# A change to a kernel

A Trainium2 kernel in Tile for eight cores. Each change is traced through the code before it is run; then its result is given, and at the end why.

## The inputs

From the reference program:

~~~python
kernel_name = 'mk_audio_tower_d1_tok_audfeat1024_r4_acee5c'
~~~

The reference program's inputs, by name, type and shape, before any split over the cores:

~~~text
x: bfloat16 [128, 125, 256]
L0_tok_Wv: bfloat16 [256, 256]
L0_tok_bv: bfloat16 [256]
L0_tok_Wo: bfloat16 [256, 256]
L0_tok_bo: bfloat16 [256]
L0_tok_decay_w: bfloat16 [32]
L0_attn_log_dt: bfloat16 [256]
L0_attn_log_A_real: bfloat16 [256, 32]
L0_attn_A_imag: bfloat16 [256, 32]
L0_attn_C: bfloat16 [256, 32, 2]
L0_attn_D: bfloat16 [256]
L0_ffn_rW1: bfloat16 [256, 1024]
L0_ffn_rb1: bfloat16 [1024]
L0_ffn_rW2: bfloat16 [1024, 1024]
L0_ffn_rb2: bfloat16 [1024]
L0_ffn_rW3: bfloat16 [1024, 8]
L0_ffn_rb3: bfloat16 [8]
L0_ffn_eW1: bfloat16 [8, 256, 1024]
L0_ffn_eb1: bfloat16 [8, 1024]
L0_ffn_eW2: bfloat16 [8, 1024, 256]
L0_ffn_eb2: bfloat16 [8, 256]
~~~

## The kernel

This version passes the check below.

~~~python
import math
from contextlib import ExitStack
import numpy as np
import concourse.bass as bass
from concourse import mybir
from concourse.libnrt import PhysicalAddress, get_dma_mask_from_physical, logical_to_physical_core_id
F32 = mybir.dt.float32
F16 = mybir.dt.float16
BF16 = mybir.dt.bfloat16
ALU = mybir.AluOpType
ACT = mybir.ActivationFunctionType
AX = mybir.AxisListType
T_IN = 125
T = 126
D = 256
NB = 16
E = 8
CAP = 19
H = 1024
GB = 4
NG = NB // GB
GT = GB * T
SL = E * CAP
MAGIC = 12582912.0
TWO_PI = 6.2831850
KSC = 512.0
def input_shard_spec():
    ax = ("core_a", "core_b", "hbm")
    return {
        "x": (ax, None, None),
        "L0_attn_log_dt": (ax,),
        "L0_attn_log_A_real": (ax, None),
        "L0_attn_A_imag": (ax, None),
        "L0_attn_C": (ax, None, None),
        "L0_attn_D": (ax,),
    }
ENG = 8
def _route(arm):
    rank = arm.logical % 8
    first = arm.logical - rank
    phys = [logical_to_physical_core_id(first + r, arm.node_id_4, trn_type="TRN2") for r in (rank, 0)]
    free = get_dma_mask_from_physical(phys[0], phys[1])
    mine = [e for e in range(16) if free >> e & 1][:ENG]
    assert len(mine) == ENG
    pa = PhysicalAddress.from_phys(phys[1])
    return rank, pa, sum(1 << e for e in mine)
def _consts():
    f = np.arange(T) + 0.5
    ang = 2 * np.pi * np.outer(np.arange(T), f) / (2 * T)
    fc, fs = np.cos(ang), -np.sin(ang)
    c16 = np.zeros((128, 2 * 128 + 5 * T), np.float16)
    c16[:, 0:128] = np.eye(128)
    c16[:T, 128:128 + T] = np.triu(np.ones((T, T)), 1)
    c16[:T, 256:] = np.concatenate([fc, fs, fc.T, fs.T, -fc.T], axis=1)
    cf = np.zeros((128, 32 + 128), np.float32)
    cf[:, 0:19] = np.arange(CAP) - 1000.0
    cf[:, 19] = -0.5
    cf[:, 20] = math.pi / 2
    for q in range(4):
        cf[32 * q:32 * q + 32, 24 + q] = 1.0
    cf[:, 32:] = np.arange(128)
    return c16, cf
def kernel(tc, ins, outs):
    nc = tc.nc
    out = outs[0]
    import ml_dtypes
    bf = ml_dtypes.bfloat16
    c16_np, cf_np = _consts()
    c_f16 = nc.inline_tensor(c16_np, name="c_f16")
    c_bf = nc.inline_tensor(np.eye(128).astype(bf), name="c_bf")
    c_f = nc.inline_tensor(cf_np, name="c_f")
    c_z = nc.inline_tensor(np.zeros((16 * D,), bf), name="c_z")
    x = ins["x"]
    g_ = lambda k: ins["L0_" + k]
    V = nc.vector
    mult, add, sub = ALU.mult, ALU.add, ALU.subtract
    with (
        tc.sbuf_pool(name="cst", bufs=1) as cp,
        tc.sbuf_pool(name="wrk", bufs=2) as wp,
        tc.psum_pool(name="ps", bufs=1) as pp,
        tc.tile_pool(name="dr", bufs=1, space=bass.MemoryType.DRAM) as dp,
        ExitStack() as late_stack,
    ):
        ph_stack = ExitStack()
        ph = ph_stack.enter_context(tc.sbuf_pool(name="ph", bufs=1))
        def se_ps(shape, dt=F32, name="se"):
            return pp.tile(shape, dt, name=name, tag="se", bufs=4)
        def mm_ps(shape, dt=F32, name="mm"):
            return pp.tile(shape, dt, name=name, tag="mm", bufs=3)
        def tp_ps(shape, dt, name="tp"):
            return pp.tile(shape, dt, name=name, tag="tp", bufs=1)
        ld = nc.sync.dma_start
        la = ph.tile([128, 8], BF16, name="la")
        ldt = ph.tile([128, 32], BF16, name="ldt")
        ai = ph.tile([128, 8], BF16, name="ai")
        cc_ = ph.tile([128, 8, 2], BF16, name="cc_")
        cfs = cp.tile([128, 32 + 128], F32, name="cfs")
        wbuf = dp.tile([288], BF16, name="wbuf")
        wb = wbuf[:]
        w_in = g_("tok_decay_w")
        flat = lambda k, off, dims: bass.AP(g_(k), off, dims)
        zs = c_z[0:125]
        wo = ph.tile([128, 2, D], BF16, name="wo")
        wv = ph.tile([128, 2, D], BF16, name="wv")
        idb = cp.tile([128, 128], BF16, name="idb")
        wt = cp.tile([T_IN, T], BF16, name="wt")
        wtr = ph.tile([T_IN, T], BF16, name="wtr")
        x_sb = ph.tile([T_IN, NB, D], BF16, name="x_sb")
        c16 = cp.tile([128, 256 + 5 * T], F16, name="c16")
        idh = c16[:, 0:128]
        ustr = c16[:, 128:256]
        dft = [c16[:T, 256 + i * T:256 + (i + 1) * T] for i in range(5)]
        rows = ph.tile([1, 640], BF16, name="rows")
        bvc = ph.tile([128, 2], BF16, name="bvc")
        brow = ph.tile([96, 128], BF16, name="brow")
        ld(ldt[:], flat("attn_log_dt", 0, [[0, 128], [1, 32]]))
        nc.scalar.dma_start(la[:], flat("attn_log_A_real", 0, [[1, 128], [128, 8]]))
        ld(cfs[:], c_f[:, :])
        nc.scalar.dma_start(ai[:], flat("attn_A_imag", 0, [[1, 128], [128, 8]]))
        ld(bass.AP(wb.tensor, wb.offset, [[157, 2], [1, 125]]), bass.AP(zs.tensor, 0, [[125, 2], [1, 125]]))
        ld(wbuf[125:157], w_in[:])
        ld(idb[:], c_bf[:, :])
        ld(wo[:], g_("tok_Wo")[:, :].rearrange("(a p) k -> p a k", p=128))
        ld(wv[:], g_("tok_Wv")[:, :].rearrange("(a p) d -> p a d", p=128))
        ld(x_sb[:, 0:GB], x[0:GB].rearrange("b t d -> t b d"))
        ld(cc_[:], flat("attn_C", 0, [[2, 128], [256, 8], [1, 2]]))
        ld(wtr[:], bass.AP(wb.tensor, wb.offset + 32, [[1, T_IN], [1, T]]))
        ld(c16[:], c_f16[:, :])
        ld(rows[:, 0:256], g_("tok_bo")[:].unsqueeze(0))
        ld(rows[:, 512:544], w_in[:].unsqueeze(0))
        ld(bvc[:], g_("tok_bv")[:].rearrange("(a p) -> p a", p=128))
        ld(rows[:, 256:288], g_("attn_D")[:].unsqueeze(0))
        for g in range(1, NG):
            ld(x_sb[:, g * GB:(g + 1) * GB], x[g * GB:(g + 1) * GB].rearrange("b t d -> t b d"))
        ld(rows[:, 544:552], g_("ffn_rb3")[:].unsqueeze(0))
        ld(brow[0:8], g_("ffn_rb1")[:].rearrange("(m p) -> m p", p=128))
        ld(brow[8:16], g_("ffn_rb2")[:].rearrange("(m p) -> m p", p=128))
        ld(brow[16:80], g_("ffn_eb1")[:, :].rearrange("e (m p) -> (e m) p", p=128))
        ld(brow[80:96], g_("ffn_eb2")[:, :].rearrange("e (m p) -> (e m) p", p=128))
        rw1 = cp.tile([128, 2, H], BF16, name="rw1")
        ld(rw1[:], g_("ffn_rW1")[:, :].rearrange("(k p) h -> p k h", p=128))
        rw2 = cp.tile([128, 8, H], BF16, name="rw2")
        rw3 = cp.tile([128, 8, E], BF16, name="rw3")
        ew1 = cp.tile([128, E, 2, H], BF16, name="ew1")
        ew2 = cp.tile([128, E, 8, D], BF16, name="ew2")
        def load_big():
            V.tensor_copy(rw2[0:1, 0, 0:1], ksl[0:1, 0:1])
            for k in range(8):
                ld(rw2[:, k], g_("ffn_rW2")[k * 128:(k + 1) * 128, :])
            ld(rw3[:], g_("ffn_rW3")[:, :].rearrange("(k p) e -> p k e", p=128))
            for e in range(E):
                ld(ew1[:, e], g_("ffn_eW1")[e].rearrange("(k p) h -> p k h", p=128))
                ld(ew2[:, e], g_("ffn_eW2")[e].rearrange("(k p) d -> p k d", p=128))
        ones = cp.tile([1, 128], F16, name="ones")
        V.memset(ones[:], 1.0)
        wz = ph.tile([128, 512], F16, name="wz")
        V.memset(wz[:], 0.0)
        wps = se_ps([128, 512], name="wps")
        for _ in range(4):
            nc.tensor.matmul(wps[:], lhsT=wz[:, 0:128], rhs=wz[:], start=True, stop=True)
        G = nc.gpsimd
        for _ in range(10):
            nc.tensor.matmul(wps[:], lhsT=wz[:, 0:128], rhs=wz[:], start=True, stop=True)
        sp = ph.tile([128, 28, 8], F32, name="sp")
        dt4 = ph.tile([128, 8, 4], F32, name="dt4")
        cnt = [0]
        def S():
            cnt[0] += 1
            return sp[:, cnt[0] - 1]
        dt, eA, na, b, th, tau = S(), S(), S(), S(), S(), S()
        with tc.manual_schedule(engines={mybir.EngineType.Activation}):
            nc.scalar.activation(dt4[:].rearrange("p h q -> p (h q)"), ldt[:], ACT.Exp)
            nc.scalar.activation(eA, la[:], ACT.Exp)
            mq = cfs[:, 24:28].unsqueeze(1).to_broadcast([128, 8, 4])
            V.tensor_tensor(dt4[:], dt4[:], mq, mult)
            V.tensor_reduce(dt, dt4[:], AX.X, add)
            V.scalar_tensor_tensor(th, ai[:], 1.0 / (2 * math.pi), dt, mult, mult)
            V.scalar_tensor_tensor(na, eA, -1.0, dt, mult, mult)
            BIG = [128, 8, 128]
            lg_ = cfs[:, 32:160].unsqueeze(1).to_broadcast(BIG)
            bt = lambda nm, d=F32: ph.tile(BIG, d, name=nm)
            th_b, rr = bt("th_b"), bt("rr")
            fr, ab = th_b, rr
            en, cs, sn = bt("en", F16), bt("cs", F16), bt("sn", F16)
            vr, vi = cs, sn
            V.tensor_tensor(th_b[:], th.unsqueeze(2).to_broadcast(BIG), lg_, mult)
            nc.scalar.activation(tau, na, ACT.Tanh, scale=-0.5)
            for hh in range(8):
                nc.scalar.activation(en[:, hh], cfs[:, 32:160], ACT.Exp, scale=na[:, hh:hh + 1])
            fr1, s1, sb_ = S(), S(), S()
            V.tensor_scalar(fr1, th, MAGIC, MAGIC, add, sub)
            V.tensor_scalar(rr[:], th_b[:], MAGIC, MAGIC, add, sub)
            V.tensor_tensor(fr1, th, fr1, sub)
            V.tensor_tensor(fr[:], th_b[:], rr[:], sub)
            woT = ph.tile([128, 2, D], BF16, name="woT")
            wtp = tp_ps([128, 2, D], BF16)
            for a in range(2):
                for k in range(2):
                    nc.tensor.transpose(wtp[:, k, a * 128:(a + 1) * 128], wo[:, a, k * 128:(k + 1) * 128], idb[:])
            nc.scalar.copy(woT[:], wtp[:])
            V.tensor_scalar(ab[:].bitcast(mybir.dt.int32), fr[:].bitcast(mybir.dt.int32), 0x7FFFFFFF, None, ALU.bitwise_and)
            wr0 = wtr[:]
            G.tensor_copy(wt[:], bass.AP(wr0.tensor, wr0.offset + T - 1, [list(wr0.ap[0]), [-1, T]]))
            wcp = mm_ps([128, 2, D], name="wcp")
            for dch in range(2):
                for k in range(2):
                    nc.tensor.matmul(
                        wcp[:, dch], lhsT=wv[:, k, dch * 128:(dch + 1) * 128], rhs=woT[:, k],
                        start=(k == 0), stop=(k == 1),
                    )
            wct = ph.tile([128, 2, D], F16, name="wct")
            bcp = mm_ps([1, D], name="bcp")
            for k in range(2):
                nc.tensor.matmul(bcp[:], lhsT=bvc[:, k:k + 1], rhs=woT[:, k], start=(k == 0), stop=(k == 1))
            nc.scalar.copy(wct[:], wcp[:])
            nc.scalar.activation(s1, fr1, ACT.Sin, scale=TWO_PI / 2)
            nc.scalar.activation(sb_, fr1, ACT.Sin, scale=TWO_PI)
            nc.scalar.activation(sn[:], fr[:], ACT.Sin, scale=TWO_PI)
            nc.scalar.activation(cs[:], ab[:], ACT.Sin, scale=-TWO_PI, bias=cfs[:, 20:21])
        em, ee, zr, zi, t1, t2, t3, t4, den = S(), S(), S(), S(), S(), S(), S(), S(), S()
        cr, ci, wr_, wi_, CR, CI = S(), S(), S(), S(), S(), S()
        V.tensor_scalar(t1, tau, 1.0, None, add)
        V.reciprocal(t1, t1)
        V.scalar_tensor_tensor(em, tau, -2.0, t1, mult, mult)
        V.tensor_scalar(ee, em, 1.0, None, add)
        V.tensor_tensor(den, eA, eA, mult)
        V.tensor_tensor(t3, ai[:], ai[:], mult)
        V.tensor_tensor(den, den, t3, add)
        V.reciprocal(den, den)
        V.tensor_scalar(den, den, 2.0 * KSC, None, mult)
        V.tensor_tensor(cr, cc_[:, :, 0], den, mult)
        V.tensor_tensor(ci, cc_[:, :, 1], den, mult)
        V.tensor_tensor(t2, s1, s1, mult)
        V.tensor_tensor(t2, t2, ee, mult)
        V.scalar_tensor_tensor(zr, t2, -2.0, em, mult, add)
        V.tensor_tensor(zi, ee, sb_, mult)
        V.tensor_tensor(t1, zi, ai[:], mult)
        V.tensor_tensor(t2, zr, eA, mult)
        V.tensor_tensor(wr_, t1, t2, sub)
        V.tensor_tensor(t3, zi, eA, mult)
        V.tensor_tensor(t4, zr, ai[:], mult)
        V.scalar_tensor_tensor(wi_, t3, -1.0, t4, mult, sub)
        V.tensor_tensor(t1, cr, wr_, mult)
        V.tensor_tensor(t2, ci, wi_, mult)
        V.tensor_tensor(CR, t1, t2, sub)
        V.tensor_tensor(t3, cr, wi_, mult)
        V.tensor_tensor(t4, ci, wr_, mult)
        V.scalar_tensor_tensor(CI, t3, -1.0, t4, mult, sub)
        crb = ph.tile([128, 8, 4], F16, name="crb")
        cib = ph.tile([128, 8, 4], F16, name="cib")
        V.tensor_tensor(crb[:], CR.unsqueeze(2).to_broadcast([128, 8, 4]), mq, mult)
        V.tensor_tensor(cib[:], CI.unsqueeze(2).to_broadcast([128, 8, 4]), mq, mult)
        sw = ph.tile([1, 1], F32, name="sw")
        V.tensor_reduce(sw[:], rows[:, 512:544], AX.X, add)
        bc = ph.tile([1, D], F16, name="bc")
        V.scalar_tensor_tensor(bc[:], bcp[:], sw[:], rows[:, 0:256], mult, add)
        for _ in range(8):
            nc.tensor.matmul(wps[:], lhsT=wz[:, 0:128], rhs=wz[:], start=True, stop=True)
        bcbp = mm_ps([T, D], name="bcbp")
        nc.tensor.matmul(bcbp[:], lhsT=ones[:, :T], rhs=bc[:], start=True, stop=True)
        bcb = ph.tile([T, D], F32, name="bcb")
        nc.scalar.copy(bcb[:], bcbp[:])
        V.tensor_tensor(vi[:], en[:], sn[:], mult)
        V.tensor_tensor(vr[:], en[:], cs[:], mult)
        ksl = ph.tile([T, 64], F16, name="ksl")
        ksa = ph.tile([T, 8, 64], F16, name="ksa")
        ks = ph.tile([T, 2, D], F16, name="ks")
        def k_spectrum():
            ktp = mm_ps([128, 32], name="ktp")
            for hh in range(8):
                o = ktp[:, 4 * hh:4 * hh + 4]
                nc.tensor.matmul(o, lhsT=vr[:, hh], rhs=crb[:, hh], start=True, stop=False)
                nc.tensor.matmul(o, lhsT=vi[:, hh], rhs=cib[:, hh], start=False, stop=True)
            kts = ph.tile([T, 32], F16, name="kts")
            V.tensor_scalar(kts[:], ktp[:T], 1.0 / KSC, None, mult)
            V.scalar_tensor_tensor(kts[0:1], ktp[0:1], 1.0 / KSC, rows[:, 256:288], mult, add)
            khp = mm_ps([T, 2, 32], name="khp")
            for c in range(2):
                nc.tensor.matmul(khp[:, c], lhsT=dft[c], rhs=kts[:], start=True, stop=True)
            V.tensor_scalar(ksl[:], khp[:].rearrange("p c h -> p (c h)"), 1.0 / T, None, mult)
            with tc.collective(replica_groups=[list(range(8))], shared_outs=[ksa[:]], sems=1) as cc:
                cc.remote_dma_broadcast_einops(ksa[:], ksl[:], remote_sem=cc.sems[0], repeat="R p f -> S p R f")
                cc.wait_inc(cc.sems[0], 16, acquire=[ksa[:]])
        def ks_merge():
            V.tensor_copy(ks[:].rearrange("p c (r h) -> p c r h", r=8), ksa[:].rearrange("p r (c h) -> p c r h", c=2))
        bia = cp.tile([128, 96], F32, name="bia")
        nb1 = cp.tile([128, E, 8], F32, name="nb1")
        b1h = cp.tile([128, E, 8], F16, name="b1h")
        rb3 = cp.tile([1, GB, E], F16, name="rb3")
        def biases():
            btp = tp_ps([128, 96], BF16)
            nc.tensor.transpose(btp[:], brow[:], idb[:96, :96])
            nc.scalar.copy(bia[:], btp[:])
            G.tensor_scalar(nb1[:].rearrange("p e m -> p (e m)"), bia[:, 16:80], -1.0, None, mult)
            G.tensor_copy(b1h[:].rearrange("p e m -> p (e m)"), bia[:, 16:80])
            G.tensor_copy(rb3[:], rows[:, 544:552].unsqueeze(1).to_broadcast([1, GB, E]))
        h_sb = cp.tile([T, NB, D], F32, name="h_sb")
        usa = ph.tile([T, 8, 2, 2, D], F16, name="usa")
        ev = [0]
        def evac_relu(dst, src, bias):
            ev[0] += 1
            if ev[0] % 2:
                nc.scalar.activation(dst, src, ACT.Relu, bias=bias)
            else:
                nc.vector.tensor_scalar(dst, src, bias, 0.0, ALU.add, ALU.max)
        def evac_copy(dst, src):
            ev[0] += 1
            if ev[0] % 2:
                nc.scalar.copy(dst, src)
            else:
                nc.vector.tensor_copy(dst, src)
        def ln(src, norm_src, dst, nm):
            st = wp.tile([T, 2, 6], F32, name="st" + nm)
            mv = wp.tile([T, 2, 2], F32, name="mv" + nm)
            rs = wp.tile([T, 2], F32, name="rs" + nm)
            for i in range(2):
                V.bn_stats(st[:, i], src[:, i])
                V.bn_aggr(mv[:, i], st[:, i])
            V.tensor_scalar(rs[:], mv[:, :, 1], 1e-5, None, add)
            G.tensor_tensor(rs[:], rs[:], cfs[:T, 19:20].to_broadcast([T, 2]), ALU.pow)
            if nm == "b":
                nr = wp.tile([T, 2], F32, name="nr")
                V.scalar_tensor_tensor(nr[:], mv[:, :, 0], -1.0, rs[:], mult, mult)
                for i in range(2):
                    nc.scalar.activation(dst[:, i], norm_src[:, i], ACT.Identity, bias=nr[:, i:i + 1], scale=rs[:, i:i + 1])
            else:
                for i in range(2):
                    V.tensor_scalar(dst[:, i], norm_src[:, i], mv[:, i, 0:1], rs[:, i:i + 1], sub, mult)
        ztok = {}
        zTs = {}
        lt = None
        everys, ccs, cstack = [], [None], [None]
        def a1(c):
            sT = wp.tile([128, 2, 2, T], F16, name="sT")
            sps = se_ps([128, 2, 2, T], name="sps")
            for k in range(2):
                for i in range(2):
                    nc.tensor.matmul(sps[:, k, i], lhsT=x_sb[:, 2 * c + i, k * 128:(k + 1) * 128], rhs=wt[:], start=True, stop=True)
            nc.scalar.copy(sT[:], sps[:])
            return sT
        def a2(c, sT):
            hp = se_ps([T, 2, D], name="hp")
            for i in range(2):
                for k in range(2):
                    nc.tensor.matmul(hp[:, i], lhsT=sT[:, k, i], rhs=wct[:, k], start=(k == 0), stop=(k == 1))
            hs = h_sb[:, 2 * c:2 * c + 2]
            V.tensor_tensor(hs, hp[:], bcb[:].unsqueeze(1).to_broadcast([T, 2, D]), add)
            u = wp.tile([T, 2, D], F16, name="u")
            ln(hs, hs, u, "a")
            return u
        def a3(c, u):
            for q in range(2):
                up = se_ps([T, 2, D], name="up")
                nc.tensor.matmul(up[:], lhsT=dft[q], rhs=u[:], start=True, stop=True)
                nc.scalar.copy(usa[:, c, q], up[:])
        def b1(c):
            us_ = usa[:, c].rearrange("p a b d -> p (a b) d")
            pa = ph.tile([T, 2, 2, D], F16, name="pa", bufs=2)
            pb = ph.tile([T, 2, 2, D], F16, name="pb", bufs=2)
            V.tensor_tensor(pa[:].rearrange("p a b d -> p (a b) d"), us_, ks[:, 0].unsqueeze(1).to_broadcast([T, 4, D]), mult)
            V.tensor_tensor(pb[:].rearrange("p a b d -> p (a b) d"), us_, ks[:, 1].unsqueeze(1).to_broadcast([T, 4, D]), mult)
            if c < 2:
                return ((dft[2], pa[:, 0]), (dft[3], pa[:, 1]), (dft[3], pb[:, 0]), (dft[4], pb[:, 1]))
            V.tensor_tensor(pa[:, 0], pa[:, 0], pb[:, 1], sub)
            G.tensor_tensor(pa[:, 1], pa[:, 1], pb[:, 0], add)
            return ((dft[2], pa[:, 0]), (dft[3], pa[:, 1]))
        def b2(c, y):
            g = c // 2
            if c % 2 == 0:
                ztok[g] = wp.tile([T, GB, D], F16, name="zt", bufs=4)
                zTs[g] = wp.tile([128, 2, GT], F16, name="zT", bufs=3)
            yp = se_ps([T, 2, D], name="yp")
            for n, (lw, rv) in enumerate(y):
                nc.tensor.matmul(yp[:], lhsT=lw, rhs=rv, start=(n == 0), stop=(n == len(y) - 1))
            hs = h_sb[:, 2 * c:2 * c + 2]
            V.tensor_tensor(hs, yp[:], hs, add)
            o = 2 * (c % 2)
            ln(hs, hs, ztok[g][:, o:o + 2], "b" if c > 1 else "c")
        def b3(c):
            g = c // 2
            zt, zT = ztok[g], zTs[g]
            o = 2 * (c % 2)
            tp = tp_ps([128, 2, 2, T], F16)
            for k in range(2):
                for i in range(2):
                    nc.tensor.transpose(tp[:, k, i], zt[:, o + i, k * 128:(k + 1) * 128], idh[:T, :T])
            nc.scalar.copy(zT[:, :, o * T:(o + 2) * T], tp[:].rearrange("p k b t -> p k (b t)"))
        def gen_b(cs_):
            ys = {}
            n = len(cs_)
            for j in range(n + 2):
                if 0 <= j - 2 < n:
                    b3(cs_[j - 2])
                    yield
                if j < n:
                    ys[j] = b1(cs_[j])
                    yield
                if 0 <= j - 1 < n:
                    b2(cs_[j - 1], ys[j - 1])
                    yield
        h2s = {}
        h2buf = cp.tile([128, 8, GT + 2], F16, name="h2buf")
        V.memset(h2buf[:, :, GT:], 0.0)
        def gen_r(g):
            zT = zTs[g]
            h1 = wp.tile([128, 8, GT], F16, name="h1", bufs=1)
            for m in range(8):
                ps = mm_ps([128, GT], name="l1")
                for k in range(2):
                    nc.tensor.matmul(ps[:], lhsT=rw1[:, k, m * 128:(m + 1) * 128], rhs=zT[:, k], start=(k == 0), stop=(k == 1))
                evac_relu(h1[:, m], ps[:], bia[:, m:m + 1])
                yield
            h2 = h2s[g] = h2buf[:, :, 0:GT]
            for m in range(8):
                ps = mm_ps([128, GT], name="l2")
                for k in range(8):
                    nc.tensor.matmul(ps[:], lhsT=rw2[:, k, m * 128:(m + 1) * 128], rhs=h1[:, k], start=(k == 0), stop=(k == 7))
                    if k in (1, 3, 5):
                        yield
                if g < 2:
                    nc.scalar.activation(h2[:, m], ps[:], ACT.Relu, bias=bia[:, 8 + m:9 + m])
                else:
                    evac_relu(h2[:, m], ps[:], bia[:, 8 + m:9 + m])
                yield
        rt = {}
        def gen_post(g):
            lp = tp_ps([128, GB, E], F32, name="lp")
            nc.tensor.matmul(lp[:], lhsT=ones[:], rhs=rb3[:], start=True, stop=False, skip_group_check=True)
            for i in range(GB):
                for k in range(8):
                    nc.tensor.matmul(lp[:, i], lhsT=h2buf[:, k, i * T:i * T + 128], rhs=rw3[:, k], start=False, stop=(k == 7), skip_group_check=True)
            lg = wp.tile([T, GB, E], F32, name="lg")
            V.tensor_copy(lg[:], lp[:T])
            m8 = wp.tile([T, GB, 8], F32, name="m8")
            for i in range(GB):
                V.max(m8[:, i], lg[:, i])
            mask = wp.tile([T, GB, E], F16, name="mask")
            V.tensor_tensor(mask[:], lg[:], m8[:, :, 1:2].to_broadcast([T, GB, E]), ALU.is_ge)
            V.tensor_tensor(lg[:], lg[:], m8[:, :, 0:1].to_broadcast([T, GB, E]), ALU.subtract)
            ex = wp.tile([T, GB, E], F32, name="ex")
            nc.scalar.activation(ex[:], lg[:], ACT.Exp)
            yield
            pp_ = tp_ps([T, GB, E], F32, name="pos")
            nc.tensor.matmul(pp_[:], lhsT=ustr[:T, :T], rhs=mask[:], start=True, stop=True)
            sm = wp.tile([T, GB], F32, name="smx")
            V.tensor_reduce(sm[:], ex[:], AX.X, ALU.add)
            V.reciprocal(sm[:], sm[:])
            gate = wp.tile([T, GB, E], F16, name="gate")
            V.tensor_tensor(gate[:], ex[:], sm[:].unsqueeze(2).to_broadcast([T, GB, E]), ALU.mult)
            pm = wp.tile([T, GB, E], F32, name="pm")
            V.scalar_tensor_tensor(pm[:], mask[:], -1000.0, pp_[:], ALU.mult, ALU.add)
            P = wp.tile([T, GB, E, CAP], F16, name="P")
            Gt = wp.tile([T, GB, E, CAP], F16, name="G")
            pmb = pm[:].rearrange("p b e -> p (b e)").unsqueeze(2).to_broadcast([T, GB * E, CAP])
            gtb = gate[:].rearrange("p b e -> p (b e)").unsqueeze(2).to_broadcast([T, GB * E, CAP])
            V.tensor_tensor(P[:].rearrange("p b e s -> p (b e) s"), pmb, cfs[:T, 0:19].unsqueeze(1).to_broadcast([T, GB * E, CAP]), ALU.is_equal)
            G.tensor_tensor(Gt[:].rearrange("p b e s -> p (b e) s"), P[:].rearrange("p b e s -> p (b e) s"), gtb, ALU.mult)
            rt[g] = (P, Gt)
            yield
        xds, gts, eos = {}, {}, {}
        def gen_head(g):
            P, Gt = rt[g]
            xd = xds[g] = lt.tile([128, 2, E, GB, CAP], F16, name="xd")
            zt = ztok[g]
            for c in range(2):
                for k in range(2):
                    dpp = se_ps([128, 2, E, CAP], name="dpp")
                    for i in range(2):
                        b = 2 * c + i
                        nc.tensor.matmul(dpp[:, i], lhsT=zt[:, b, k * 128:(k + 1) * 128], rhs=P[:, b].rearrange("p e s -> p (e s)"), start=True, stop=True)
                    evac_copy(xd[:, k, :, 2 * c:2 * c + 2, :], dpp[:].rearrange("p b e s -> p e b s"))
                    yield
            GTt = gts[g] = lt.tile([76, GB, 2, T], F16, name="GT")
            gp = tp_ps([76, GB, 2, T], F16)
            for i in range(GB):
                for hf in range(2):
                    nc.tensor.transpose(gp[:, i, hf], Gt[:, i, 4 * hf:4 * hf + 4].rearrange("p e s -> p (e s)"), idh[:T, :T])
            evac_copy(GTt[:], gp[:])
            yield
        NSL = GB * CAP
        def gen_e(g):
            xd = xds[g]
            eo = eos[g] = lt.tile([128, 2, GB, E, CAP], F16, name="eo")
            hids = {}
            def l1(e, mh):
                if mh == 0:
                    hids[e] = lt.tile([128, 8, NSL], F16, name="hid", bufs=3)
                hid = hids[e]
                hps = mm_ps([128, 4, NSL], name="hps")
                for m4 in range(4):
                    m = mh * 4 + m4
                    for k in range(2):
                        nc.tensor.matmul(hps[:, m4], lhsT=ew1[:, e, k, m * 128:(m + 1) * 128], rhs=xd[:, k, e].rearrange("p b s -> p (b s)"), start=(k == 0), stop=(k == 1))
                if mh == 0:
                    V.tensor_tensor(hid[:, 0:4], hps[:], nb1[:, e, 0:4].unsqueeze(2).to_broadcast([128, 4, NSL]), ALU.max)
                else:
                    for m4 in range(4):
                        m = 4 + m4
                        nc.scalar.activation(hid[:, m], hps[:, m4], ACT.Relu, bias=bia[:, 16 + e * 8 + m:17 + e * 8 + m])
            def l2(e, dch):
                hid = hids[e]
                eps_ = se_ps([128, GB, CAP], name="eps")
                for k in range(8):
                    nc.tensor.matmul(eps_[:].rearrange("p b s -> p (b s)"), lhsT=ew2[:, e, k, dch * 128:(dch + 1) * 128], rhs=hid[:, k], start=(k == 0), stop=(k == 7))
                V.tensor_scalar(eo[:, dch, :, e], eps_[:], ec[:, e, dch:dch + 1], None, ALU.add)
            l1(0, 0)
            yield
            l1(0, 1)
            yield
            for e in range(E):
                for q in range(2):
                    if e + 1 < E:
                        l1(e + 1, q)
                        yield
                for q in range(2):
                    l2(e, q)
                    yield
        def gen_tail(g):
            eo, GTt = eos[g], gts[g]
            for c in range(2):
                et = tp_ps([76, 2, 2, 2, 128], F16)
                es = lt.tile([76, 2, 2, 2, 128], F16, name="es")
                for i in range(2):
                    for hf in range(2):
                        for dch in range(2):
                            nc.tensor.transpose(et[:, i, hf, dch], eo[:, dch, 2 * c + i, 4 * hf:4 * hf + 4].rearrange("p e s -> p (e s)"), idh[:])
                nc.scalar.copy(es[:, 0], et[:, 0])
                V.tensor_copy(es[:, 1], et[:, 1])
                yield
                op = se_ps([T, 2, D], name="op")
                for i in range(2):
                    for hf in range(2):
                        nc.tensor.matmul(op[:, i], lhsT=GTt[:, 2 * c + i, hf], rhs=es[:, i, hf].rearrange("p a d -> p (a d)"), start=(hf == 0), stop=(hf == 1))
                b0 = g * GB + 2 * c
                og = lt.tile([T, 2, D], BF16, name="og")
                V.tensor_tensor(og[:], op[:], h_sb[:, b0:b0 + 2], add)
                if g % 2 == 0 and c == 0:
                    cstack[0] = ExitStack()
                    ccs[0] = cstack[0].enter_context(
                        tc.collective(
                            replica_groups=[list(range(8))], shared_outs=[t[:] for t in everys], sems=4, stream=f"out{g // 2}"
                        )
                    )
                cc = ccs[0]
                n = 2 * (g % 2) + c
                every = everys[n]
                for arm in tc.SwitchCoreId([mybir.EngineType.Pool], n=512):
                    rank, pa, mask = _route(arm)
                    cc.remote_dma(
                        every[:, rank], og[:].rearrange("p b d -> p (b d)"), remote_sem=cc.sems[n],
                        pid=pa.pnc, routing_id=pa.rid, dma_engine_mask=mask,
                    )
                    if rank == 0:
                        cc.wait_inc(cc.sems[n], 8 * ENG, acquire=[every[:]])
                if n == 3:
                    cstack[0].close()
                for r in range(8):
                    nc.sync.dma_start(
                        out[r * NB + b0:r * NB + b0 + 2].rearrange("b t d -> t b d"),
                        every[:, r].rearrange("p (b d) -> p b d", b=2),
                    )
                yield
        ec = cp.tile([128, E, 2], F32, name="ec")
        def gen_init_e():
            ecp = se_ps([128, E, 2], name="ecp")
            for e in range(E):
                for dch in range(2):
                    for k in range(4):
                        nc.tensor.matmul(ecp[:, e, dch:dch + 1], lhsT=ew2[:, e, k, dch * 128:(dch + 1) * 128], rhs=b1h[:, e, k:k + 1], start=(k == 0), stop=(k == 3))
            V.tensor_tensor(ec[:].rearrange("p e d -> p (e d)"), ecp[:].rearrange("p e d -> p (e d)"), bia[:, 80:96], add)
            yield
        def gen_swap():
            nonlocal lt
            ph_stack.close()
            lt = late_stack.enter_context(tc.sbuf_pool(name="late", bufs=2, reuse_waits="tile"))
            for c in range(4):
                everys.append(lt.tile([T, 8, 2 * D], BF16, name=f"every{c}", bufs=1))
                ld(everys[c][:].rearrange("p r f -> p (r f)"), bass.AP(c_z, 0, [[0, T], [1, 16 * D]]))
            yield
        def seq(*fs):
            for f in fs:
                yield from f()
        def weave(main, bg, every, first=0):
            for n, _ in enumerate(main):
                if bg is not None and n >= first and (n - first) % every == 0:
                    next(bg, None)
        def drain(bg):
            for _ in bg:
                pass
        sT_, u_, y_ = {}, {}, {}
        def stage(c, s):
            if s == 0:
                sT_[c] = a1(c)
            elif s == 1:
                u_[c] = a2(c, sT_.pop(c))
            elif s == 2:
                a3(c, u_.pop(c))
            elif s == 3:
                y_[c] = b1(c)
            elif s == 4:
                b2(c, y_.pop(c))
            else:
                b3(c)
        stage(0, 0)
        stage(1, 0)
        k_spectrum()
        load_big()
        for c, s in ((0, 1), (1, 1), (0, 2), (1, 2)):
            stage(c, s)
        ks_merge()
        for c, s in ((0, 3), (1, 3), (0, 4), (1, 4), (0, 5), (1, 5)):
            stage(c, s)
        biases()
        todo = [(2 * i + s, -s, c) for i, c in enumerate(range(2, 8)) for s in range(6)]
        def gen_rest():
            for _, s, c in sorted(todo):
                stage(c, -s)
                yield
        bb = gen_rest()
        for _ in range(6):
            next(bb)
        weave(gen_r(0), bb, 2)
        b_rest = bb
        bb = seq(lambda: gen_post(0), lambda: b_rest, gen_init_e, gen_swap, lambda: gen_head(0))
        weave(gen_r(1), bb, 2)
        drain(bb)
        bb = gen_post(1)
        weave(gen_e(0), bb, 8, 2)
        drain(bb)
        bb = seq(lambda: gen_tail(0), lambda: gen_head(1))
        weave(gen_r(2), bb, 4, 2)
        drain(bb)
        bb = gen_post(2)
        weave(gen_e(1), bb, 8, 2)
        drain(bb)
        bb = seq(lambda: gen_tail(1), lambda: gen_head(2))
        weave(gen_r(3), bb, 4, 2)
        drain(bb)
        bb = seq(lambda: gen_post(3), lambda: gen_head(3))
        weave(gen_e(2), bb, 4, 2)
        drain(bb)
        bb = gen_tail(2)
        weave(gen_e(3), bb, 4, 2)
        drain(bb)
        drain(gen_tail(3))
~~~

## The check

Each version is built for the chip and then run in the instruction-level simulator with its race detector on. The run must end, and the outputs must be finite and agree with the reference within bounds. A version can fail by a data race, a semaphore race, a deadlock, NaN or inf, wrong values, a read of memory that it has not written, or a refusal by the build. The simulator fills memory that was never written with NaN and refuses most reads of bytes that still belong to an earlier tile. Tile gives a tile its slot at its first write; tiles of one tag take their slots in the order in which the code first writes them, while other ready work may be reordered; a deadlock over slots is found when the kernel is built. The race detector takes semaphore waits and drains, with what follows from them, as order. Queue order serves between TensorE's matmuls and transposes, except in the row-tile case below; on another engine it does not order a compute instruction's write after an earlier compute instruction's read, whatever the distance. It also counts as data races, when nothing orders them, two engines on one PSUM bank and 32-partition quadrant, reads included; two matmuls from different row tiles of one tiling mode into one bank and quadrant; and two Pool instructions in which different Q7 cores both read or both write the same 16 partitions, the cores being counted from each operand's start partition. A wait on an engine's compute instruction covers its earlier compute instructions. Most reads of SBUF or PSUM bytes last written under another tensor's name are refused, padding included.

## Change 1, to the kernel above

~~~diff
--- before.py
+++ after.py
@@ -449,8 +449,8 @@
             V.tensor_tensor(gate[:], ex[:], sm[:].unsqueeze(2).to_broadcast([T, GB, E]), ALU.mult)
             pm = wp.tile([T, GB, E], F32, name="pm")
             V.scalar_tensor_tensor(pm[:], mask[:], -1000.0, pp_[:], ALU.mult, ALU.add)
-            P = wp.tile([T, GB, E, CAP], F16, name="P")
-            Gt = wp.tile([T, GB, E, CAP], F16, name="G")
+            P = wp.tile([T, GB, E, CAP], F16, name="P", bufs=3)
+            Gt = wp.tile([T, GB, E, CAP], F16, name="G", bufs=3)
             pmb = pm[:].rearrange("p b e -> p (b e)").unsqueeze(2).to_broadcast([T, GB * E, CAP])
             gtb = gate[:].rearrange("p b e -> p (b e)").unsqueeze(2).to_broadcast([T, GB * E, CAP])
             V.tensor_tensor(P[:].rearrange("p b e s -> p (b e) s"), pmb, cfs[:T, 0:19].unsqueeze(1).to_broadcast([T, GB * E, CAP]), ALU.is_equal)
@@ -458,39 +458,43 @@
             rt[g] = (P, Gt)
             yield
         xds, gts, eos = {}, {}, {}
+        SETS = [(0, 4), (4, 8), (8, 14), (14, 16)]
+        MAXN = 6
         def gen_head(g):
-            P, Gt = rt[g]
-            xd = xds[g] = lt.tile([128, 2, E, GB, CAP], F16, name="xd")
-            zt = ztok[g]
-            for c in range(2):
+            s0, s1 = SETS[g]
+            xd = xds[g] = lt.tile([128, 2, E, MAXN, CAP], F16, name="xd")
+            GTt = gts[g] = lt.tile([76, MAXN, 2, T], F16, name="GT")
+            for b0 in range(s0, s1, 2):
+                P, Gt = rt[b0 // GB]
+                zt = ztok[b0 // GB]
+                j, q = b0 - s0, b0 % GB
                 for k in range(2):
                     dpp = se_ps([128, 2, E, CAP], name="dpp")
                     for i in range(2):
-                        b = 2 * c + i
-                        nc.tensor.matmul(dpp[:, i], lhsT=zt[:, b, k * 128:(k + 1) * 128], rhs=P[:, b].rearrange("p e s -> p (e s)"), start=True, stop=True)
-                    evac_copy(xd[:, k, :, 2 * c:2 * c + 2, :], dpp[:].rearrange("p b e s -> p e b s"))
+                        nc.tensor.matmul(dpp[:, i], lhsT=zt[:, q + i, k * 128:(k + 1) * 128], rhs=P[:, q + i].rearrange("p e s -> p (e s)"), start=True, stop=True)
+                    evac_copy(xd[:, k, :, j:j + 2, :], dpp[:].rearrange("p b e s -> p e b s"))
                     yield
-            GTt = gts[g] = lt.tile([76, GB, 2, T], F16, name="GT")
-            gp = tp_ps([76, GB, 2, T], F16)
-            for i in range(GB):
-                for hf in range(2):
-                    nc.tensor.transpose(gp[:, i, hf], Gt[:, i, 4 * hf:4 * hf + 4].rearrange("p e s -> p (e s)"), idh[:T, :T])
-            evac_copy(GTt[:], gp[:])
-            yield
-        NSL = GB * CAP
+                gp = tp_ps([76, 2, 2, T], F16, name="gp")
+                for i in range(2):
+                    for hf in range(2):
+                        nc.tensor.transpose(gp[:, i, hf], Gt[:, q + i, 4 * hf:4 * hf + 4].rearrange("p e s -> p (e s)"), idh[:T, :T])
+                evac_copy(GTt[:, j:j + 2], gp[:])
+                yield
         def gen_e(g):
             xd = xds[g]
-            eo = eos[g] = lt.tile([128, 2, GB, E, CAP], F16, name="eo")
+            n = SETS[g][1] - SETS[g][0]
+            NSL = n * CAP
+            eo = eos[g] = lt.tile([128, 2, MAXN, E, CAP], F16, name="eo")
             hids = {}
             def l1(e, mh):
                 if mh == 0:
-                    hids[e] = lt.tile([128, 8, NSL], F16, name="hid", bufs=3)
+                    hids[e] = lt.tile([128, 8, MAXN * CAP], F16, name="hid", bufs=3)[:, :, :NSL]
                 hid = hids[e]
                 hps = mm_ps([128, 4, NSL], name="hps")
                 for m4 in range(4):
                     m = mh * 4 + m4
                     for k in range(2):
-                        nc.tensor.matmul(hps[:, m4], lhsT=ew1[:, e, k, m * 128:(m + 1) * 128], rhs=xd[:, k, e].rearrange("p b s -> p (b s)"), start=(k == 0), stop=(k == 1))
+                        nc.tensor.matmul(hps[:, m4], lhsT=ew1[:, e, k, m * 128:(m + 1) * 128], rhs=xd[:, k, e, :n].rearrange("p b s -> p (b s)"), start=(k == 0), stop=(k == 1))
                 if mh == 0:
                     V.tensor_tensor(hid[:, 0:4], hps[:], nb1[:, e, 0:4].unsqueeze(2).to_broadcast([128, 4, NSL]), ALU.max)
                 else:
@@ -499,10 +503,10 @@
                         nc.scalar.activation(hid[:, m], hps[:, m4], ACT.Relu, bias=bia[:, 16 + e * 8 + m:17 + e * 8 + m])
             def l2(e, dch):
                 hid = hids[e]
-                eps_ = se_ps([128, GB, CAP], name="eps")
+                eps_ = se_ps([128, n, CAP], name="eps")
                 for k in range(8):
                     nc.tensor.matmul(eps_[:].rearrange("p b s -> p (b s)"), lhsT=ew2[:, e, k, dch * 128:(dch + 1) * 128], rhs=hid[:, k], start=(k == 0), stop=(k == 7))
-                V.tensor_scalar(eo[:, dch, :, e], eps_[:], ec[:, e, dch:dch + 1], None, ALU.add)
+                V.tensor_scalar(eo[:, dch, :n, e], eps_[:], ec[:, e, dch:dch + 1], None, ALU.add)
             l1(0, 0)
             yield
             l1(0, 1)
@@ -517,7 +521,8 @@
                     yield
         def gen_tail(g):
             eo, GTt = eos[g], gts[g]
-            for c in range(2):
+            s0, s1 = SETS[g]
+            for c in range((s1 - s0) // 2):
                 et = tp_ps([76, 2, 2, 2, 128], F16)
                 es = lt.tile([76, 2, 2, 2, 128], F16, name="es")
                 for i in range(2):
@@ -531,18 +536,18 @@
                 for i in range(2):
                     for hf in range(2):
                         nc.tensor.matmul(op[:, i], lhsT=GTt[:, 2 * c + i, hf], rhs=es[:, i, hf].rearrange("p a d -> p (a d)"), start=(hf == 0), stop=(hf == 1))
-                b0 = g * GB + 2 * c
+                b0 = s0 + 2 * c
+                n = b0 // 2 % 4
                 og = lt.tile([T, 2, D], BF16, name="og")
                 V.tensor_tensor(og[:], op[:], h_sb[:, b0:b0 + 2], add)
-                if g % 2 == 0 and c == 0:
+                if n == 0:
                     cstack[0] = ExitStack()
                     ccs[0] = cstack[0].enter_context(
                         tc.collective(
-                            replica_groups=[list(range(8))], shared_outs=[t[:] for t in everys], sems=4, stream=f"out{g // 2}"
+                            replica_groups=[list(range(8))], shared_outs=[t[:] for t in everys], sems=4, stream=f"out{b0 // 8}"
                         )
                     )
                 cc = ccs[0]
-                n = 2 * (g % 2) + c
                 every = everys[n]
                 for arm in tc.SwitchCoreId([mybir.EngineType.Pool], n=512):
                     rank, pa, mask = _route(arm)
@@ -630,13 +635,13 @@
         bb = seq(lambda: gen_tail(0), lambda: gen_head(1))
         weave(gen_r(2), bb, 4, 2)
         drain(bb)
-        bb = gen_post(2)
-        weave(gen_e(1), bb, 8, 2)
+        bb = seq(lambda: gen_post(2))
+        weave(gen_r(3), bb, 3, 2)
         drain(bb)
-        bb = seq(lambda: gen_tail(1), lambda: gen_head(2))
-        weave(gen_r(3), bb, 4, 2)
+        bb = seq(lambda: gen_post(3), lambda: gen_head(2))
+        weave(gen_e(1), bb, 3, 1)
         drain(bb)
-        bb = seq(lambda: gen_post(3), lambda: gen_head(3))
+        bb = seq(lambda: gen_tail(1), lambda: gen_head(3))
         weave(gen_e(2), bb, 4, 2)
         drain(bb)
         bb = gen_tail(2)
~~~

### Trace

1. Hunks in order.
   - `gen_post`: tags `P` and `G` in `wrk` go from 2 to 3 slots.
   - `gen_head`: works on `SETS = [(0, 4), (4, 8), (8, 14), (14, 16)]`. `xd` and `GT` are sized by `MAXN = 6`, and `gp` shrinks to two batches.
   - `gen_e`: `n` and `NSL` vary per set. `eo` and `hid` grow to 6 batches and are sliced. `hps` and `eps` vary in width.
   - `gen_tail`: the trip count, `b0`, `n`, the collective opening and the stream name now follow the set.
   - Schedule: `gen_r(3)` with `gen_post(2)`, then `gen_e(1)` with `gen_post(3)` and `gen_head(2)`, then `gen_e(2)` with `gen_tail(1)` and `gen_head(3)`.

2. PSUM widths. For set 2, `NSL` = 6·19 = 114, so `hps` is 4·114·4 = 1824 B, under a 2 KiB bank. `eps` is 456 B. `gp` is 2·2·126·2 = 1008 B. The tags still take 4 + 3 + 1 = 8 banks.

3. Is `h2buf` overwritten while a router still reads it? There is one buffer. `weave(gen_r(3), bb, 3, 2)` first advances `gen_post(2)` at main trip 2. That step emits all `lp` matmuls reading `h2buf` and the copy to `lg`. Trips 0 to 7 of `gen_r(3)` write only `h1`, and `h2` writes begin after trip 8. The reads precede the writes in code, so Tile tracks the overwrite against group 2's values. `gen_post(3)` follows all of `gen_r(3)`. This closes.

4. Are the routing tiles ready and still live? `gen_head(2)` takes b0 = 8, 10, 12, so it needs `rt[2]`, then `rt[3]` with q = 0. `seq(lambda: gen_post(3), lambda: gen_head(2))` sets `rt[3]` first. `gen_head(3)` has b0 = 14, q = 2, again `rt[3]`. `P` and `G` of group 3 take group 0's slot of three, whose readers in `gen_head(0)` were emitted long before. `ztok` has four slots for four groups. Closed.

5. Slots in `late`, two each for `xd`, `GT` and `eo`.
   - `xd[2]` takes `xd[0]`'s slot, whose last reader is `gen_e(0)`, drained earlier.
   - `GT[2]` takes `GT[0]`'s slot, last read in `gen_tail(0)`, drained earlier.
   - `xd[3]` waits for `gen_e(1)`, drained before `gen_head(3)`.
   - `GT[3]` waits for `gen_tail(1)`, which precedes `gen_head(3)` in the same `seq`.
   - `eo[2]` waits for `gen_tail(0)`, and `eo[3]` for `gen_tail(1)`.
   No cycle of slots forms.

6. Are unwritten parts of the six-batch tiles read? Sets 0 and 1 fill j = 0, 2 and read `xd[:, k, e, :n]` with n = 4. Set 2 fills j = 0, 2, 4. Set 3 fills j = 0 and reads `:2`. `eo` is written at `:n` and transposed at 2c + i, at most 3, 3, 5 and 1. `hid` is cut to `[:, :, :NSL]`, and both its writes and its reads use that view. The slice `xd[:, k, e, :n]` has batch step 19 and inner step 1, so flattening it is legal. No stale read.

7. Collective indices. `n = b0 // 2 % 4` gives 0, 1 for set 0; 2, 3 for set 1; 0, 1, 2 for set 2 (b0 = 8, 10, 12); and 3 for set 3 (b0 = 14). Openings fall at b0 = 0 and 8, with streams `out0` and `out1`. Closings at `n == 3` come at b0 = 6 and 14. Each semaphore carries one exchange of 8·8 per collective, the count in `wait_inc`. The second collective now stays open from `gen_tail(2)` into `gen_tail(3)`, with each wait beside its send. `gen_tail(3)` has one trip, so `es` and `et` are single uses. Output rows cover all 16 batches once.

8. Does everything fit? Bytes per partition, padded to 32.
   - `cst`: `ew1` 32768, `ew2` 32768, `rw2` 16384, `h_sb` 16384, `h2buf` 8096, `rw1` 4096, together 110496. The small ones are `cfs` 640, `c16` 1792, `idb` 256, `wt` 256, `rw3` 128, `ones` 256, `bia` 384, `nb1` 256, `b1h` 128, `rb3` 64, `ec` 64, together 4224. Total 114720.
   - `wrk`: `sT` 2048, `u` 2048, `zt` 8192, `zT` 6048, `h1` 8064, and `P` and `G` 6·1216 = 7296. Router smalls (`lg`, `m8`, `mask`, `ex`, `smx`, `gate`, `pm`) are 1344 and `ln` smalls 832. Total 35872, formerly 33440.
   - `late`: four `every` tiles of 8192 = 32768, `xd` 2·3648 = 7296, `GT` 2·3040 = 6080, `eo` 7296, `hid` 3·1824 = 5472, `es` 4096, `og` 2048. Total 65056.
   - Sum: 114720 + 35872 + 65056 = 215648.

9. Against which limit? The Trainium skill's SBUF page gives 224 KiB active per partition, less 16 KiB for the DMA descriptor scratch, so about 208 KiB = 212992 B. The sum exceeds that by 2656 B. As a cross-check on the passing code, its `late` is 32768 + 4864 + 4032 + 4864 + 3648 + 4096 + 2048 = 56320. Its `ph` pool is larger: `usa` 16384, `x_sb` 8192, `th_b` and `rr` 8192, the three `BIG` halves 6144, `pa` and `pb` 8192, and about 12064 of smaller tiles, near 59168. The old peak is 114720 + 33440 + 59168 = 207328, under 212992 by 5664 B. The hand sum therefore agrees with a kernel that built.

10. Does any reuse rescue the total? `ph_stack.close()` runs before `late` opens, so `late` already stands in `ph`'s place and the two are not added together. `cst` and `wrk` stay open to the end. `P` and `G` at three slots and `late` at six batches are all reserved together. The added 2432 B in `wrk` plus `late` rising 5888 B above the old `ph` is 8320 B, more than the 5664 B of slack. The exact scratch reserve the builder applies is not in the printed lines. The figure used is the Trainium skill's approximate one.

11. Weighing. Order, slots, indices and semaphores all close. The one place that does not is SBUF space, which is met at the build, before anything runs. The forecast is a refusal for lack of room. The doubt lies in the approximate 208 KiB limit, since the overrun is only about 2.6 KiB.

Verdict before the run: the build refuses it (chance of passing: 36 in 100).

### Result

The version was refused by the build.

~~~text
ValueError: Not enough space for pool "late" with 63.53125 kb per partition, max_allocated=0 in MemoryType.SB. There was 60.78125 kb per partition left
Pool allocated at kernel.py:642
~~~

## Trying a fix

Steps 8 to 11 found this fault. Step 8's 65056 B for `late` is the message's 63.53125 kb; 60.78125 kb, 62240 B, was left, so 2816 B must go. Only set 2 needs six batches, yet both slots of `xd`, `GT` and `eo` have them.

~~~diff
--- before.py
+++ after.py
@@ -463,6 +463,7 @@
         def gen_head(g):
             s0, s1 = SETS[g]
-            xd = xds[g] = lt.tile([128, 2, E, MAXN, CAP], F16, name="xd")
-            GTt = gts[g] = lt.tile([76, MAXN, 2, T], F16, name="GT")
+            wid = (MAXN, GB)[g % 2]
+            xd = xds[g] = lt.tile([128, 2, E, wid, CAP], F16, name="xd", tag=f"xd{g % 2}", bufs=1)
+            GTt = gts[g] = lt.tile([76, wid, 2, T], F16, name="GT", tag=f"GT{g % 2}", bufs=1)
             for b0 in range(s0, s1, 2):
                 P, Gt = rt[b0 // GB]
@@ -485,5 +486,6 @@
             n = SETS[g][1] - SETS[g][0]
             NSL = n * CAP
-            eo = eos[g] = lt.tile([128, 2, MAXN, E, CAP], F16, name="eo")
+            wid = (MAXN, GB)[g % 2]
+            eo = eos[g] = lt.tile([128, 2, wid, E, CAP], F16, name="eo", tag=f"eo{g % 2}", bufs=1)
             hids = {}
             def l1(e, mh):
~~~

Four-batch slots for the odd sets save 1216 B in `xd`, 1008 B in `GT` and 1216 B in `eo`, 3440 B in all. `late` becomes 61616 B, 624 B under what was left. Sets 0 and 2 share one slot and sets 1 and 3 the other, as step 5 traced, so no new wait cycle appears. The remaining risk is a fault the build had not yet reached, such as the sliced `hid` or the reordered routing. Chance of passing: 85 in 100.

The patched version passed the check.

The run confirms that `late` now fits and that no second fault was hidden; it was not run on a chip. The patch cures the fault for the check and gives up nothing: set 2 keeps six batches, each tag pair still holds two tiles, and `P` and `G` keep three slots. In the forecast "1008 B in `GT`" is 1024, since 3024 B pad to 3040; so "3440 B" is 3456, "61616 B" is 61600 and "624 B" is 640.

## Why change 1 failed

The rule comes from the refusal: a pool must fit in what the pools still open leave of the partition. `cst` and `wrk` stay open to the end, so growth in `wrk` counts against `late` too. Undoing the growth of `wrk` alone would still leave `late` 384 B short. Before the change `late` needed 56320 B, less than the `ph` it replaces, and `wrk` 33440 B.

On a chip. The build refuses this version, so no program exists and nothing reaches a chip.

The trace in hindsight. The forecast was right, and steps 8 and 9 decided it. Step 9's "exceeds that by 2656 B" rests on the approximate 208 KiB; by the trace's own sums the room was 212832 B, 160 less. That settles the doubt of steps 10 and 11 about the limit. In step 7 the word "now" in "now stays open" is wrong: in the passing kernel the second collective also opens in `gen_tail(2)` and closes in `gen_tail(3)`.

To carry over. When a change enlarges pool tiles or adds slots, sum, for each moment at which a pool opens, all pools open then, in padded bytes, and compare with the usable bytes of a partition.
